# Group norm, frequency-domain gating with residual, second group norm, 3x3 convolution

A Trainium2 kernel in raw Bass, and a series of changes to it. Each change is traced through the code, then its result is given.

The kernel normalises `x`, quantises its absolute values, projects them onto low-frequency tables by matmul, and forms the 1x1 product kept in `value`. Eight trips of `triple` over three members each then run on all engines: PE makes fields, queries and mask transposes, ACT squares, takes roots and spreads the column maxima, DVE reduces maxima and applies the gain, and the Pool queue adds the residual and reloads tables. ACT and DVE gather statistics of the result, DVE finishes the second group norm, and the 3x3 convolution runs over 16-row strips with operands split into a high and a low part. SBUF is reused heavily, with many views of `scratch` and with `v_ring`, `xc`, `t_buf` and `v_buf` placed over the closed `front` tensors. Every hand-over between engines is a counted semaphore, and DVE's own dependent steps wait on `dve_step` or on another counted semaphore.

## The inputs

The reference program's inputs, by name, type and shape:

~~~text
x: float32 [1, 256, 96, 96]
L0_conv_Wq: float32 [256, 256]
L0_conv_bq: float32 [256]
L0_conv_Wk: float32 [256, 256]
L0_conv_bk: float32 [256]
L0_conv_Wv: float32 [256, 256]
L0_conv_bv: float32 [256]
L1_conv_weight_matrix: float32 [2304, 256]
~~~

## The kernel

This version passes the check below. Parts that the changes do not touch are left out, as marked.

~~~python
from contextlib import ExitStack
import numpy as np
import concourse.bass as bass
from concourse import mybir
ALU = mybir.AluOpType
ACT = mybir.ActivationFunctionType
AX = mybir.AxisListType
F32 = mybir.dt.float32
F32R = mybir.dt.float32r
BF16 = mybir.dt.bfloat16
U16 = mybir.dt.uint16
P = 128
C, H, W = 256, 96, 96
HALVES = C // P
PIX = H * W
TILES = PIX // P
CHUNK = 512
CHUNKS = PIX // CHUNK
CT = CHUNK // P
PAIRS = CHUNKS // 2
VLEAD = CHUNKS - PAIRS - 1
GROUPS = 32
GC = C // GROUPS
MODS = 8
NB = 25
RC = 3 * P
RT = RC // P
RCH = PIX // RC
TRIPLES = MODS
MEMBERS = RCH // TRIPLES
ROUND = 2.0 ** 23
LOADS = 6
LOADW = PIX // LOADS
EXT_FIRST = 4
ACT_LOADS = (1, 2, 3, 4)
EPS = 1e-5
SBLK = 32
SK = 3 * SBLK
NK = 3 * HALVES
POS = 6
WT = 4
CR = 16
TR = CR // WT
CCH = H // CR
CW = CR * W
XR = CR + 2
VS = 3
YS = 20
def frequency_tables():
    def f32r(a):
        b = a.astype(np.float32).view(np.uint32).astype(np.uint64)
        b = (b + 0x7FF + ((b >> 12) & 1)) & 0xFFFFF000
        return b.astype(np.uint32).view(np.float32)
    def bf16_bits(a):
        b = a.astype(np.float32).view(np.uint32).astype(np.uint64)
        return ((b + 0x7FFF + ((b >> 16) & 1)) >> 16).astype(np.uint16)
    def bf16_value(bits):
        return (bits.astype(np.uint32) << 16).view(np.float32).astype(np.float64)
    def basis(n):
        a = 2 * np.pi * np.arange(n) / n
        return np.stack([np.ones(n), np.cos(a), np.sin(a), np.cos(2 * a), np.sin(2 * a)])
# ... lines 62 to 70 left out
    def even(b):
        return np.stack([b[0], 2 * b[1], 2 * b[2], b[3], b[4]])
    def odd(b):
        z = np.zeros_like(b[0])
        return np.stack([z, z, z, -b[4], b[3]])
# ... lines 76 to 84 left out
def small_constants():
    out = np.zeros((P, 2 * P + SK), np.float32)
    out[:, :P] = np.eye(P)
    out[:, P:2 * P] = np.kron(np.eye(P // GC), np.full((GC, GC), 1.0 / GC))
    for a in range(3):
        for b in range(3):
            for r in range(NB):
                out[a * SBLK + r, 2 * P + b * SBLK + r] = 1.0
    return out
def past(value):
    return not isinstance(value, int) or value > 0
def peeled(eng, count, body):
    body(0, True)
    with eng.Fori(1, count) as i:
        body(i, False)
def alternating(eng, body, lo, hi):
    if lo == 0:
        body(0, 0, 0)
        body(1, 1, 0)
    if hi > max(lo, 1):
        with eng.Fori(max(lo, 1), hi) as j:
            body(2 * j, 0, j)
            body(2 * j + 1, 1, j)
def build(nc, x, wqT, bq, wvT, bv, wconv, forward, inverse, consts, out):
    ctx = ExitStack()
    with ctx:
        def sb(name, shape, dt=F32):
            return ctx.enter_context(nc.sbuf_tensor(name, shape, dt))
        def sem(name):
            return ctx.enter_context(nc.semaphore(name))
# ... lines 115 to 119 left out
        def fb(name, shape, dt=F32):
            return front.enter_context(nc.sbuf_tensor(name, shape, dt))
        with nc.sbuf_tensor("xn", [P, HALVES, PIX], F32) as xn:
            pass
        u_w = sb("u_w", [P, NK, POS, 2, C], F32R)
        region_w = fb("region_w", [P, NK * 3 * C])
        fwd_words = TILES * SK // 2
        fwd_u16 = region_w[:, 0:fwd_words].bitcast(U16)
        fwd_sb = region_w[:, 0:fwd_words].bitcast(BF16)
        raw = region_w[:, 0:NK * 3 * C].rearrange("p (n r o) -> p n r o", n=NK, r=3)
        bq_rows = region_w[:, fwd_words:fwd_words + C]
        bq_rest = region_w[:, fwd_words + C:fwd_words + 2 * C]
        sums_sb = region_w[:, fwd_words + 2 * C:fwd_words + 3 * C]
        scratch = fb("scratch", [P, 5632])
        level = scratch[:, 0:2048].rearrange("p (s a n) -> p s a n", s=2, a=HALVES)
        nearest = scratch[:, 2048:3072].bitcast(BF16).rearrange("p (s a n) -> p s a n", s=2, a=HALVES)
        whole = scratch[:, 3072:4096].bitcast(BF16).rearrange("p (s a n) -> p s a n", s=2, a=HALVES)
        qT = scratch[:, 4096:5120].bitcast(BF16).rearrange("p (s t c) -> p s t c", s=2, t=CT)
        wv_sb = scratch[:, 5120:5632].rearrange("p (a o) -> p a o", a=HALVES)
        table_ring = fb("table_ring", [SK, MEMBERS, 2, RC], F32R)
        sq_re = scratch[:, 0:HALVES * RC]
        sq_im = scratch[:, HALVES * RC:2 * HALVES * RC]
        fq = scratch[:, 2 * HALVES * RC:5 * HALVES * RC].rearrange("p (u a n) -> p u a n", u=MEMBERS, a=HALVES)
        x_ring = scratch[:, 5 * HALVES * RC:5 * HALVES * RC + 3 * RC].rearrange("p (u n) -> p u n", u=3)
        mask_rep = scratch[:, 5 * HALVES * RC + 3 * RC:5 * HALVES * RC + 4 * RC].rearrange(
            "p (d g k) -> p d g k", d=RT, k=MODS)
        w_sum = fb("w_sum", [P, 2, C])
        w_exact = fb("w_exact", [P, 4, C])
        class_max = fb("class_max", [P, MEMBERS, MODS, RT])
        column_max = fb("column_max", [P, MEMBERS * MODS, RT])
        wq_sb = fb("wq_sb", [P, HALVES, C])
        cst = fb("cst", [P, 2 * P + SK])
        ident, group_mean, stacker = cst[:, 0:P], cst[:, P:2 * P], cst[0:SK, 2 * P:2 * P + SK]
        ident_b = fb("ident_b", [P, P], BF16)
        ones_b = fb("ones_b", [SK, P], BF16)
        bq_parts = fb("bq_parts", [SK, C], BF16)
        bq_cast = fb("bq_cast", [SK, C], BF16)
        stacked = fb("stacked", [SK, C], F32R)
        bv_sb = fb("bv_sb", [P, HALVES])
        stats = fb("stats", [P, HALVES, RCH, 6])
        sums_x1 = stats[:, 1, RCH // 2:].rearrange("p (k n) s -> p k (n s)", k=3)
        shift = fb("shift", [P, 2])
        sums_x = fb("sums_x", [P, 3, len(ACT_LOADS)])
        mv = fb("mv", [P, HALVES, 2])
        gn_t = fb("gn_t", [P, 8, HALVES])
        ext = fb("ext", [P, 2, LOADS])
        qz = fb("qz", [P, 6, HALVES])
        front.close()
        v_ring = sb("v_ring", [P, VS, 2, TR, HALVES, W + 2], F32R)
        xc = sb("xc", [P, XR, HALVES, W])
        t_buf = sb("t_buf", [P, 2, TR, HALVES * W])
        v_buf = sb("v_buf", [P, 2, TR, HALVES * W])
        odd_b = sb("odd_b", [P, HALVES, TR, W])
        sum_b = sb("sum_b", [P, HALVES, TR, W])
        psum = ctx.enter_context(nc.psum_tensor("psum", [P, 8, CHUNK], F32))
        qT_ps = psum[:, 0:2].rearrange("p s n -> p (s n)").bitcast(BF16).rearrange(
            "p (s t c) -> p s t c", s=2, t=CT)
        v_ps = psum[:, 4:6]
        v_first_ps = [psum[:, 2 * c:2 * c + 2] for c in range(LOADW // CHUNK)]
        sums_ps = psum[:, 6]
        small_ps = psum[:, 7]
        field_ps = psum[:, 0:4, 0:RC].rearrange("p (f a) n -> p f a n", f=2)
        query_ps = psum[:, 4:4 + RT, 0:C]
        mask_ps = psum[:, 7, 0:RC]
        s_x = [[sem(f"x_in{a}_{i}") for i in range(LOADS)] for a in range(HALVES)]
        s_cst, s_wv, s_bias, s_fwd, s_wq = (sem(n) for n in (
            "cst_in", "wv_in", "bias_in", "fwd_in", "wq_in"))
        s_table = [sem(f"table_in{u}") for u in range(MEMBERS)]
        s_xr = [sem(f"x_again{u}") for u in range(3)]
        dve_step = sem("dve_step")
        s_prep, s_bq = sem("prep_done"), sem("bq_parts_step")
        s_ident = sem("bf16_identities")
        s_gps = sem("group_psum")
        s_gin = sem("group_in")
        s_var = sem("variance_ready")
        s_std = sem("std_ready")
        s_norm = sem("norm_ready")
        s_shift, s_sums = sem("shift_ready"), sem("shifted_sums")
        s_shift1, s_sums1 = sem("shift_ready_layer1"), sem("shifted_sums_layer1")
        s_xn = [sem("xn_ready0"), sem("xn_ready1")]
        s_ext = sem("extrema_ready")
        s_qz = sem("level_scale_ready")
        s_abs, s_level, s_near, s_quant = (sem(n) for n in (
            "abs_ready", "level_ready", "nearest_ready", "quantised"))
        s_T, s_qT, s_dft = sem("transposed"), sem("qT_ready"), sem("sums_added")
        s_v, s_vout = sem("v_product"), sem("v_ready")
        s_ssb, s_stack_ps, s_stack = (sem(n) for n in ("sums_copied", "sums_stacked_psum", "sums_stacked"))
        s_field, s_sq, s_pow, s_fq = (sem(n) for n in (
            "field_ready", "squares_ready", "power_ready", "fq_ready"))
        s_query, s_qmax = sem("query_ready"), sem("query_reduced")
        s_col, s_rep, s_mT = sem("column_max_step"), sem("mask_spread"), sem("mask_transposed")
        s_gain, s_x1, s_stat2 = sem("gained"), sem("x1_ready"), sem("x1_counted")
# ... lines 212 to 219 left out
        def weight(n, p):
            if p < 4:
                return w_exact[:, p]
            return raw[:, bass.ds(n, 1), (0, 2)[p - 4]].rearrange("p o c -> p (o c)")
        def weight_part(n, p, part):
            return u_w[:, bass.ds(n, 1), p, part].rearrange("p o c -> p (o c)")
        def member(i, j):
            return bass.ds((i + TRIPLES * j) * RC, RC)
        def transformed(p):
            return v_buf[:, p % 2].rearrange("p t (k w) -> p (t k) w", w=W)
        def split_part(p, part):
            return v_ring[:, p % VS, part, :, :, 1:W + 1].rearrange("p t k w -> p (t k) w")
        def product(p, m):
            return psum[:, (HALVES * p + m) % 6, 0:TR * W].rearrange("p (t w) -> p t w", w=W)
        @block.sync
        def _(sp):
# ... lines 236 to 249 left out
            for n in range(NK):
                used = -(-(n + 1) * 3 * C // (CT * SK // 2))
                if used > CHUNKS:
                    sp.wait_ge(s_bq, 8)
                    sp.wait_ge(s_stack_ps, 1)
                sp.wait_ge(s_dft, min(used, CHUNKS))
                sp.dma_start(raw[:, n], wconv.rearrange("(a p) (s r o) -> a p s r o", p=P, s=3, r=3)[n // 3, :, n % 3]
                             ).then_inc(s_raw[used > CHUNKS], 16)
            def x_again(i, first):
                for n in range(MEMBERS * HALVES):
                    j, a = n // HALVES, n % HALVES
                    if past(6 * i + n - 2):
                        sp.wait_ge(s_x1, 6 * i + n - 2)
                    sp.dma_start(x_ring[:, n % 3], x[a * P:(a + 1) * P, member(i, j)]).then_inc(s_xr[n % 3], 16)
            sp.wait_ge(s_v, 2 * CHUNKS)
            peeled(sp, TRIPLES, x_again)
            with sp.Fori(0, CCH) as i:
                sp.wait_ge(s_y, YS * i + YS)
                sp.dma_start(out.rearrange("(a p) n -> p a n", p=P)[:, :, bass.ds(i * CW, CW)],
                             value[:, :, bass.ds(i * CW, CW)]).then_inc(s_stored, 16)
            sp.wait_ge(s_stored, 16 * CCH)
        @block.gpsimd
        def _(pool):
            def table(i, j):
                pool.dma_start(table_ring[:, j], inverse[:, bass.ds(i + TRIPLES * j, 1)].rearrange(
                    "k o f n -> k (o f) n")).then_inc(s_table[j], 16)
# ... lines 276 to 282 left out
            for c in range(LOADS):
                v = xn[:, 0, c * LOADW:(c + 1) * LOADW]
                pool.tensor_scalar(v, v, rstd[:, 0, 0:1], nbias[:, 0, 0:1], ALU.mult, ALU.add).then_inc(s_xn[0], 1)
            def residual(i, j):
                for a in range(HALVES):
                    n = HALVES * j + a
                    pool.wait_ge(s_xr[n % 3], 16 * (2 * i + n // 3 + 1))
                    pool.wait_ge(s_gain, 6 * i + n + 1)
                    v = value[:, a, member(i, j)]
                    pool.tensor_tensor(v, v, x_ring[:, n % 3], ALU.add).then_inc(s_x1, 1)
            def weights_lo(n, j):
                for k, p in enumerate(((4, 5), (0, 1), (2, 3))[j]):
                    pool.wait_ge(s_whi, 6 * n + 2 * j + k + 1)
                    pool.tensor_tensor(weight_part(n, p, 1), weight(n, p), weight_part(n, p, 0).bitcast(F32),
                                       ALU.subtract).then_inc(s_wlo, 1)
            def triple(i, tables=True, before=True, unit=None):
                for j in range(MEMBERS):
                    if tables:
                        pool.wait_ge(s_field, 3 * i + j + 1)
                        table(i + 1, j)
                    if before:
                        residual(i - 1, j)
                    if unit is not None:
                        weights_lo(unit, j)
            pool.wait_ge(s_bias, 16 * 4)
            done = 0
            for part in range(3):
                rows = slice(part * SBLK, part * SBLK + 1)
                src = bq_rows if part == 0 else bq_rest
                pool.tensor_copy(bq_cast[:, :], src[0:SK, :]).then_inc(s_bq, 1)
                pool.wait_ge(s_bq, done + 1)
                pool.tensor_copy(bq_parts[rows, :], bq_cast[rows, :]).then_inc(s_bq, 1)
                pool.wait_ge(s_bq, done + 2)
                if part < 2:
                    pool.tensor_tensor(bq_rest[0:SK, :], src[0:SK, :], bq_cast[:, :], ALU.subtract).then_inc(s_bq, 1)
                    pool.wait_ge(s_bq, done + 3)
                done += 3
            triple(0, before=False, unit=0)
# ... lines 321 to 331 left out
        def _(act):
            def std(n, lo, hi):
                act.wait_ge(s_var, n)
                act.activation(gn_t[:, 4, lo:hi], gn_t[:, 3, lo:hi], ACT.Sqrt).then_inc(s_std, 1)
            def normalise(i):
                v = xn[:, 1, i * LOADW:(i + 1) * LOADW]
                act.activation(v, v, ACT.Identity, bias=nbias[:, 0, 1:2], scale=rstd[:, 0, 1:2]).then_inc(s_xn[1], 1)
            def shifted_sums():
                act.wait_ge(s_shift, 1)
                for n, i in enumerate(ACT_LOADS):
                    act.wait_ge(s_x[1][i], 16)
                    for k, func in enumerate((ACT.Identity, ACT.Square)):
                        act.activation(value[:, k, n * LOADW:(n + 1) * LOADW], xn[:, 1, i * LOADW:(i + 1) * LOADW],
                                       func, bias=shift[:, 0:1], accum_out=sums_x[:, k, n:n + 1]).then_inc(s_sums, 1)
            def absolute(c, slot):
                act.activation(level[:, slot], xn[:, :, bass.ds(c * CHUNK, CHUNK)], ACT.Abs).then_inc(s_abs, 1)
            def levels(c, slot, j, copy=True):
                if past(c - 1):
                    act.wait_ge(s_above, c - 1)
                if past(c - 1):
                    absolute(c, slot)
                act.wait_ge(s_abs, c + 1)
                for a in range(HALVES):
                    act.activation(level[:, slot, a], level[:, slot, a], ACT.Relu, bias=qz[:, 4, a:a + 1],
                                   scale=qz[:, 3, a:a + 1]).then_inc(s_level, 1)
                if copy:
                    v_copy(j + (VLEAD - 1), slot)
            def v_copy(c, m, banks=v_ps):
                act.wait_ge(s_v, 2 * c + m + 1)
                act.activation(value[:, m, bass.ds(c * CHUNK, CHUNK)], banks[:, m],
                               ACT.Identity, bias=bv_sb[:, m:m + 1]).then_inc(s_vout, 1)
            std(1, 0, 1)
            shifted_sums()
            std(2, 1, 2)
            act.wait_ge(s_norm, 2)
            act.wait_ge(s_bias, 16 * 4)
            act.wait_ge(s_sums, 2 * len(ACT_LOADS))
            for i in range(LOADS):
                normalise(i)
                if 1 <= i <= LOADW // CHUNK:
                    for m in range(HALVES):
                        v_copy(i - 1, m, v_first_ps[i - 1])
            with act.Fori(LOADW // CHUNK, VLEAD) as c:
                v_copy(c, 0)
                v_copy(c, 1)
            act.wait_ge(s_xn[0], LOADS)
            absolute(0, 0)
            absolute(1, 1)
            act.wait_ge(s_qz, 2)
            alternating(act, lambda c, slot, j: levels(c, slot, j, copy=False), 0, 1)
            alternating(act, levels, 1, PAIRS)
            v_copy(CHUNKS - 2, 0)
            v_copy(CHUNKS - 2, 1)
            v_copy(CHUNKS - 1, 0)
            def squares(i, j):
                n = 3 * i + j
                act.wait_ge(s_field, n + 1)
                if past(n):
                    act.wait_ge(s_pow, n)
                if past(2 * n - 10):
                    act.wait_ge(s_sums1, 2 * n - 10)
                act.activation(sq_im.rearrange("p (a n) -> p a n", a=HALVES), field_ps[:, 1], ACT.Square
                               ).then_inc(s_sq, 1)
                if past(n):
                    act.wait_ge(s_fq, n)
                act.activation(sq_re.rearrange("p (a n) -> p a n", a=HALVES), field_ps[:, 0], ACT.Square
                               ).then_inc(s_sq, 1)
            def root(i, j):
                n = 3 * i + j
                act.wait_ge(s_pow, n + 1)
                if past(3 * n - 6):
                    act.wait_ge(s_query, 3 * n - 6)
                act.activation(fq[:, j].rearrange("p a n -> p (a n)"), sq_re, ACT.Sqrt).then_inc(s_fq, 1)
            def spread(i, j):
                act.wait_ge(s_col, 5 * i + 5)
                if past(3 * i + j):
                    act.wait_ge(s_mT, 3 * i + j)
                src = column_max.rearrange("p (k j) (d g) -> p j d g k", j=MEMBERS, g=1)[:, j]
                act.activation(mask_rep, src.broadcast_to([P, RT, P // MODS, MODS]), ACT.Copy).then_inc(s_rep, 1)
            def weights_hi(n, j):
                if j > 0:
                    act.wait_ge(s_wexact, 6 * n + 2 * j + 2)
                for p in ((4, 5), (0, 1), (2, 3))[j]:
                    act.activation(weight_part(n, p, 0), weight(n, p), ACT.Copy).then_inc(s_whi, 1)
            def x1_sums(i, j):
                if not past(i) and j == 0:
                    act.wait_ge(s_shift1, 1)
                act.wait_ge(s_x1, 6 * i + 2 * j + 2)
                if past(6 * i + 2 * j):
                    act.wait_ge(s_sums1, 6 * i + 2 * j)
                for k, func in enumerate((ACT.Identity, ACT.Square)):
                    act.activation(sq_im[:, k * RC:(k + 1) * RC], value[:, 1, member(i, j)], func, bias=shift[:, 1:2],
                                   accum_out=sums_x1[:, k, bass.ds(i + TRIPLES * j, 1)]).then_inc(s_sums1, 1)
            def triple(i, query=True, before=True, unit=None):
                for j in range(MEMBERS):
                    if query:
                        squares(i, j)
                    if before and j > 0:
                        spread(i - 1, j - 1)
                    elif before and past(i - 1):
                        spread(i - 2, MEMBERS - 1)
                    if isinstance(i, int) and i == 0 and j == 0:
                        v_copy(CHUNKS - 1, 1)
                    if query:
                        root(i, j)
                    if unit is not None:
                        weights_hi(unit, j)
                    if before and j == MEMBERS - 1:
                        x1_sums(i - 1, 0)
                    elif before and past(i - 1):
                        x1_sums(i - 2, j + 1)
            act.wait_ge(s_raw[0], 4 * 16)
            triple(0, before=False, unit=0)
            triple(1, unit=1)
            act.wait_ge(s_raw[1], 2 * 16)
            with act.Fori(2, NK) as i:
                triple(i, unit=i)
            with act.Fori(NK, TRIPLES) as i:
                triple(i)
            triple(TRIPLES, query=False)
            spread(TRIPLES - 1, MEMBERS - 1)
            x1_sums(TRIPLES - 1, 1)
            x1_sums(TRIPLES - 1, 2)
            std(3, 0, 2)
            act.wait_ge(s_norm, 3)
            act.wait_ge(s_zero, 3)
            def rows(c, lo, n, halves=(0, 1)):
                for k in halves:
                    src = value[:, k, bass.ds(c * CW + (lo - 1) * W, n * W)]
                    act.activation(xc[:, lo:lo + n, k, :], src.rearrange("p (h w) -> p h w", w=W), ACT.Identity,
                                   bias=nbias[:, 1, k:k + 1], scale=rstd[:, 1, k:k + 1]).then_inc(s_xc, 1)
            def next_rows(c, last=False):
                act.wait_ge(s_vt, POS * c)
                act.activation(xc[:, 0:2], xc[:, CR:XR], ACT.Copy).then_inc(s_halo, 1)
                act.wait_ge(s_halo, c + 1)
                if last:
                    act.activation(xc[:, XR - 1], zeros[:, :, :], ACT.Copy).then_inc(s_halo, 1)
                rows(c, 2, CR - 1 if last else CR)
            def hi(c, p, first=False):
                q = POS * c + p
                act.wait_ge(s_vt, q + 1)
                if not (first and p < VS):
                    act.wait_ge(s_m, 2 * q - 2 * VS + 2)
                act.activation(split_part(p, 0), transformed(p), ACT.Copy).then_inc(s_hi, 1)
            def copy_product(i, p, first):
                for m in range(HALVES):
                    act.wait_ge(s_m, 2 * (POS * i + p) + m + 1)
                    if p == 3 or not first:
                        act.wait_ge(s_y, YS * i + (8 if p == 3 else 0))
                    act.activation(odd_b[:, m], product(p, m), ACT.Copy).then_inc(s_e, 1)
            def conv_copies(i, first=False, before_last=False, last=False):
                for p in range(POS):
                    if p in (2, 4):
                        copy_product(i, p - 1, first)
                    if p < POS - 2:
                        hi(i, p + 2, first)
                    elif not last:
                        hi(i + 1, p + 2 - POS)
                    if p == 2 and not last:
                        next_rows(i + 1, before_last)
            act.activation(xc[:, 0], zeros[:, :, :], ACT.Copy).then_inc(s_halo, 1)
# ... lines 493 to 501 left out
        def _(pe):
            def group_sums(n, lo, hi):
                pe.wait_ge(s_gin, 2 * n + 1)
                pe.matmul(small_ps[:, 8 * n:8 * n + hi - lo], group_mean, mv[:, lo:hi, 0],
                          start=True, stop=True).then_inc(s_gps, 1)
                pe.wait_ge(s_gin, 2 * n + 2)
                pe.matmul(small_ps[:, 8 * n + 4:8 * n + 4 + hi - lo], group_mean, gn_t[:, 2, lo:hi],
                          start=True, stop=True).then_inc(s_gps, 1)
# ... lines 510 to 524 left out
            def sums(c, slot, start=False, stop=False):
                pe.wait_ge(s_qT, c + 1)
                for t in range(CT):
                    last = pe.matmul(sums_ps[0:SK, 0:C], fwd_sb[:, bass.ds((c * CT + t) * SK, SK)],
                                     qT[:, slot, t], start=start and t == 0, stop=stop and t == CT - 1)
                last.then_inc(s_dft, 1)
            def v_half(c, m):
                pe.wait_ge(s_vout, 2 * c + m - 1)
                for k in range(HALVES):
                    last = pe.matmul(v_ps[:, m], wv_sb[:, k, m * P:(m + 1) * P],
                                     xn[:, k, bass.ds(c * CHUNK, CHUNK)], start=k == 0, stop=k == HALVES - 1)
                last.then_inc(s_v, 1)
            pe.wait_ge(s_cst, 16)
            group_sums(0, 0, 1)
            def v_term(c, m, k):
                return pe.matmul(v_first_ps[c][:, m], wv_sb[:, k, m * P:(m + 1) * P],
                                 xn[:, k, c * CHUNK:(c + 1) * CHUNK], start=k == 0, stop=k == HALVES - 1)
# ... lines 542 to 551 left out
            pe.wait_ge(s_xn[0], LOADS)
            pe.wait_ge(s_xn[1], -(-VLEAD * CHUNK // LOADW))
            with pe.Fori(LOADW // CHUNK, VLEAD) as c:
                v_half(c, 0)
# ... lines 556 to 564 left out
            def fields(i, j):
                n = 3 * i + j
                pe.wait_ge(s_table[j], 16 * (i + 1))
                for part in (1, 0):
                    if past(2 * n - part):
                        pe.wait_ge(s_sq, 2 * n - part)
                    for a in range(HALVES):
                        last = pe.matmul(field_ps[:, part, a], stacked[:, a * P:(a + 1) * P],
                                         table_ring[:, j, part], start=True, stop=True)
                last.then_inc(s_field, 1)
            def query(i, j):
                n = 3 * i + j
                pe.wait_ge(s_fq, n + 1)
                for d in range(RT):
                    if past(3 * n + d - 2):
                        pe.wait_ge(s_qmax, 3 * n + d - 2)
                    for a in range(HALVES):
                        pe.matmul(query_ps[:, d], fq[:, j, a, d * P:(d + 1) * P], wq_sb[:, a, :],
                                  start=a == 0, stop=False)
                    pe.matmul(query_ps[:, d], ones_b[:, :], bq_parts[:, :], start=False, stop=True
                              ).then_inc(s_query, 1)
            def mask_transposes(i, j):
                pe.wait_ge(s_rep, 3 * i + j + 1)
                if past(6 * i + 2 * j):
                    pe.wait_ge(s_gain, 6 * i + 2 * j)
                for d in range(RT):
                    last = pe.transpose(mask_ps[:, d * P:(d + 1) * P],
                                        mask_rep[:, d].rearrange("p g k -> p (g k)"), ident)
                last.then_inc(s_mT, 1)
            def triple(i, last=False, before=True):
                for j in range(MEMBERS):
                    if j < MEMBERS - 1:
                        fields(i, j + 1)
                    elif not last:
                        fields(i + 1, 0)
                    if isinstance(i, int) and i == 0 and j == 0:
                        pe.wait_ge(s_vout, 2 * CHUNKS)
                    query(i, j)
                    if before:
                        mask_transposes(i - 1, j)
# ... lines 605 to 616 left out
            group_sums(2, 0, 2)
            def conv(i, first):
                for p in range(POS):
                    pe.wait_ge(s_lo, POS * i + p + 1)
                    for m in range(HALVES):
                        if p in (3, 5):
                            pe.wait_ge(s_sd, 8 * i + (3 if p == 3 else 7) + m)
                        elif p == 4:
                            pe.wait_ge(s_e, 4 * i + m + 1)
                        elif p == 0 and not first:
                            pe.wait_ge(s_e, 4 * i - 1 + m)
                        elif not first:
                            pe.wait_ge(s_y, YS * i - (3 if p == 1 else 1) + m)
                        for n in range(NK):
                            for j, (wl, vl) in enumerate(((0, 0), (0, 1), (1, 0))):
# ... lines 632 to 635 left out
                        last.then_inc(s_m, 1)
            pe.wait_ge(s_wlo, POS * NK)
            peeled(pe, CCH, conv)
        @block.vector
        def _(dve):
            steps = [0]
            def step(ins):
                steps[0] += 1
                ins.then_inc(dve_step, 1)
                dve.wait_ge(dve_step, steps[0])
            def group_norm(layer, n, lo, hi, parts):
# ... lines 647 to 668 left out
                dve.scalar_tensor_tensor(nbias[:, layer, lo:hi], row[1], -1.0, rstd[:, layer, lo:hi],
                                         ALU.mult, ALU.mult).then_inc(s_norm, 1)
            def load_stats(a, i, at):
                dve.wait_ge(s_x[a][i], 16)
                for j in range(LOADW // CHUNK):
                    ins = dve.bn_stats(stats[:, a, at + j],
                                       xn[:, a, i * LOADW + j * CHUNK:i * LOADW + (j + 1) * CHUNK])
                return ins
            tuples = stats[:, 1].rearrange("p c (h s) -> p (c h) s", s=3)
            act_tuples = tuples[:, 12:12 + len(ACT_LOADS)]
            def act_stats(layer, sums, dst, count):
                step(dve.tensor_scalar(sums[:, 2], sums[:, 0], 1.0 / count, None, ALU.mult))
                dve.tensor_scalar(dst[:, :, 1], sums[:, 2], shift[:, layer:layer + 1], None, ALU.subtract
                                  ).then_inc(dve_step, 1)
                steps[0] += 1
                step(dve.scalar_tensor_tensor(sums[:, 2], sums[:, 2], -1.0, sums[:, 0], ALU.mult, ALU.mult))
                step(dve.tensor_tensor(dst[:, :, 2], sums[:, 1], sums[:, 2], ALU.add))
            def extrema_of(a, c):
                dve.wait_ge(s_xn[a], c + 1)
                for j, op in enumerate((ALU.max, ALU.min)):
                    dve.tensor_reduce(ext[:, j, bass.ds(c, 1)], xn[:, a, bass.ds(c * LOADW, LOADW)], AX.X, op,
                                      apply_absolute_value=True).then_inc(s_ext, 1)
            def level_scale(a):
                dve.wait_ge(s_ext, 2 * LOADS * (a + 1))
                z = [qz[:, j, a:a + 1] for j in range(6)]
                step(dve.tensor_reduce(z[0], ext[:, 0, 0:LOADS], AX.X, ALU.max))
                step(dve.tensor_reduce(z[1], ext[:, 1, 0:LOADS], AX.X, ALU.min))
                step(dve.tensor_tensor(z[2], z[0], z[1], ALU.subtract))
                step(dve.reciprocal(z[5], z[2]))
                step(dve.tensor_scalar(z[3], z[5], 255.0 * (1.0 + 2.0 ** -22), None, ALU.mult))
                dve.scalar_tensor_tensor(z[4], z[1], -1.0, z[3], ALU.mult, ALU.mult).then_inc(s_qz, 1)
            def flat(t):
                return t.rearrange("p a n -> p (a n)")
            def quantise(c, slot, j):
                dve.wait_ge(s_level, 2 * c + 2)
                if past(c - 1):
                    dve.wait_ge(s_T, c - 1)
                near, out_ = flat(nearest[:, slot]), flat(whole[:, slot])
                dve.tensor_scalar(near, flat(level[:, slot]), ROUND, -ROUND, ALU.add, ALU.add).then_inc(s_near, 1)
                dve.wait_ge(s_near, c + 1)
                dve.tensor_tensor(out_, flat(level[:, slot]), near, ALU.is_lt).then_inc(s_above, 1)
                if past(c):
                    copy_tiles(c - 1, 1 - slot)
                dve.wait_ge(s_above, c + 1)
                dve.tensor_tensor(out_, near, out_, ALU.subtract).then_inc(s_quant, 1)
            def copy_tiles(c, slot):
                dve.wait_ge(s_T, c + 1)
                if past(c - 1):
                    dve.wait_ge(s_dft, c - 1)
                dve.tensor_copy(qT[:, slot], qT_ps[:, slot]).then_inc(s_qT, 1)
# ... lines 719 to 724 left out
            step(load_stats(1, 0, 0))
            dve.tensor_scalar(shift[:, 0:1], stats[:, 1, 0, 1:2], -1.0, None, ALU.mult).then_inc(s_shift, 1)
            dve.tensor_copy(ident_b[:, :], ident).then_inc(s_ident, 1)
            dve.wait_ge(s_shift, 1)
# ... lines 729 to 749 left out
            def power(c):
                dve.wait_ge(s_sq, 2 * c + 2)
                dve.tensor_tensor(sq_re, sq_re, sq_im, ALU.add).then_inc(s_pow, 1)
            def weights(n, part):
                g = [raw[:, bass.ds(n, 1), k].rearrange("p o c -> p (o c)") for k in range(3)]
                a, b = w_sum[:, 0], w_sum[:, 1]
                if part == 0:
                    if past(n):
                        dve.wait_ge(s_wexact, 6 * n)
                    dve.tensor_tensor(a, g[0], g[2], ALU.add).then_inc(s_wexact, 1)
                    dve.scalar_tensor_tensor(b, g[2], 4.0, g[0], ALU.mult, ALU.add).then_inc(s_wexact, 1)
                    return
                if part == 1:
# ... lines 763 to 767 left out
                else:
                    if past(n):
                        dve.wait_ge(s_wlo, 6 * n)
                    for p, factor in ((2, 2.0), (3, -2.0)):
                        dve.scalar_tensor_tensor(w_exact[:, p], g[1], factor, b, ALU.mult, ALU.add
                                                 ).then_inc(s_wexact, 1)
            def query_max(i, j):
                n = 3 * i + j
                if past(5 * i):
                    dve.wait_ge(s_col, 5 * i)
                for d in range(RT):
                    dve.wait_ge(s_query, 3 * n + d + 1)
                    dve.tensor_reduce(class_max[:, j, :, d], query_ps[:, d].rearrange("p (c k) -> p k c", k=MODS),
                                      AX.X, ALU.max).then_inc(s_qmax, 1)
            def columns_of_two(i):
                dve.wait_ge(s_qmax, 9 * i + 9)
                if past(3 * i):
                    dve.wait_ge(s_rep, 3 * i)
                for lo, hi, src in ((1, MODS, slice(0, MODS - 1)), (0, 1, slice(MODS - 1, MODS))):
                    dve.tensor_tensor(column_max[:, lo:hi], class_max[:, 0, lo:hi], class_max[:, 1, src], ALU.max
                                      ).then_inc(s_col, 1)
            def columns_of_three(i):
                dve.wait_ge(s_col, 5 * i + 2)
                for lo, hi, src in ((2, MODS, slice(0, MODS - 2)), (0, 2, slice(MODS - 2, MODS))):
                    dve.tensor_tensor(column_max[:, lo:hi], column_max[:, lo:hi], class_max[:, 2, src], ALU.max
                                      ).then_inc(s_col, 1)
            def columns_again(i):
                dve.wait_ge(s_col, 5 * i + 4)
                copies = column_max[:, MODS:].rearrange("p (b s) d -> p b (s d)", b=MEMBERS - 1)
                dve.tensor_copy(copies, column_max[:, 0:MODS].rearrange("p (b s) d -> p b (s d)", b=1).broadcast_to(
                    [P, MEMBERS - 1, MODS * RT])).then_inc(s_col, 1)
            def gain(i, j, a):
                v = value[:, a, member(i, j)]
                dve.scalar_tensor_tensor(v, mask_ps, 1.0, v, ALU.add, ALU.mult).then_inc(s_gain, 1)
            def x1_stats(i, j):
                dve.wait_ge(s_x1, 6 * i + 2 * j + 1)
                dve.bn_stats(stats[:, 0, bass.ds(i + TRIPLES * j, 1)].rearrange("p o s -> p (o s)"),
                             value[:, 0, member(i, j)]).then_inc(s_stat2, 1)
                if not past(i) and j == 0:
                    dve.wait_ge(s_x1, 2)
                    first = gn_t[:, 0:3, :].rearrange("p a b -> p (a b)")
                    step(dve.bn_stats(first, value[:, 1, 0:RC]))
                    dve.tensor_scalar(shift[:, 1:2], first[:, 1:2], -1.0, None, ALU.mult
                                      ).then_inc(s_shift1, 1)
            def triple(i, query=True, last=False, before=True, unit=None, next_unit=None):
                for j in range(MEMBERS):
                    maxima = query and j == MEMBERS - 1
                    if query and not (last and maxima):
                        power(3 * i + j + 1)
                    if query:
                        query_max(i, j)
                    if before:
                        dve.wait_ge(s_mT, 3 * (i - 1) + j + 1)
                        gain(i - 1, j, 0)
                    if maxima:
                        columns_of_two(i)
                    if before:
                        gain(i - 1, j, 1)
                    if maxima:
                        columns_of_three(i)
                    if j == 0 and unit is not None:
                        weights(unit, 2)
                    elif maxima and next_unit is not None:
                        weights(next_unit, 0)
                    if maxima:
                        columns_again(i)
                    if maxima and next_unit is not None:
                        weights(next_unit, 1)
                    if before and j > 0:
                        x1_stats(i - 1, j - 1)
                    elif before and past(i - 1):
                        x1_stats(i - 2, MEMBERS - 1)
            step(dve.memset(tuples[:, 0:RCH, 0], float(RC)))
            power(0)
            dve.wait_ge(s_raw[0], 4 * 16)
            weights(0, 0)
            weights(0, 1)
            triple(0, before=False, unit=0, next_unit=1)
            triple(1, unit=1, next_unit=2)
            dve.wait_ge(s_raw[1], 2 * 16)
# ... lines 848 to 855 left out
            dve.wait_ge(s_shift1, 1)
            dve.wait_ge(s_sums1, 2 * RCH)
            act_stats(1, sums_x1, tuples[:, 0:RCH], RC)
            dve.wait_ge(s_stat2, RCH)
            group_norm(1, 2, 0, 2, (RCH, RCH // 2))
            def transform(c, p):
# ... lines 862 to 869 left out
                if p == 0:
                    dve.scalar_tensor_tensor(t1, d[2], -4.0, d[4], ALU.mult, ALU.add).then_inc(s_t, 1)
                    dve.scalar_tensor_tensor(t2, d[1], -4.0, d[3], ALU.mult, ALU.add).then_inc(s_t, 1)
                elif p == 2:
                    dve.tensor_tensor(t1, d[4], d[2], ALU.subtract).then_inc(s_t, 1)
                    dve.tensor_tensor(t2, d[3], d[1], ALU.subtract).then_inc(s_t, 1)
                elif p == 4:
                    dve.scalar_tensor_tensor(t1, d[2], -5.0, d[4], ALU.mult, ALU.add).then_inc(s_t, 1)
                elif p == 5:
                    dve.scalar_tensor_tensor(t2, d[3], -5.0, d[5], ALU.mult, ALU.add).then_inc(s_t, 1)
                dve.wait_ge(s_t, POS * c + steps)
                if not (first and p < 2):
# ... lines 882 to 891 left out
            def split(c, p):
                dve.wait_ge(s_hi, POS * c + p + 1)
                dve.tensor_tensor(split_part(p, 1), transformed(p), split_part(p, 0).bitcast(F32), ALU.subtract
                                  ).then_inc(s_lo, 1)
            def out_rows(i, m, j, n=1):
                v = value[:, m, bass.ds(i * CW, CW)].rearrange("p (t j w) -> p j t w", j=WT, w=W)
                return v[:, j:j + 2 * n - 1:2]
            def add(i, m, j, term, factor):
                dst = out_rows(i, m, j).rearrange("p j t w -> p (j t) w")
                dve.scalar_tensor_tensor(dst, term, factor, dst, ALU.mult, ALU.add).then_inc(s_y, 1)
            def take(i, p, first=False):
                if p in (1, 3):
                    base = 8 * i + (0 if p == 1 else 4)
                    for m in range(HALVES):
                        dve.wait_ge(s_e, 4 * i + (p - 1) + m + 1)
                        if not (first and p == 1):
                            dve.wait_ge(s_y, YS * i + (0 if p == 1 else 8))
                        dve.tensor_tensor(sum_b[:, m], product(p - 1, m), odd_b[:, m], ALU.add
                                          ).then_inc(s_sd, 1)
# ... lines 911 to 927 left out
                elif p in (4, 5):
                    for m in range(HALVES):
                        dve.wait_ge(s_m, 2 * (POS * i + p) + m + 1)
                        dve.wait_ge(s_y, YS * i + 16)
                        add(i, m, 0 if p == 4 else 3, product(p, m), 0.25 if p == 4 else 1.0)
            def conv_steps(i, first=False, last=False):
                for p in range(POS):
                    if p < 3:
# ... lines 936 to 961 left out
def kernel(x, L0_conv_Wq, L0_conv_bq, L0_conv_Wk, L0_conv_bk, L0_conv_Wv, L0_conv_bv, L1_conv_weight_matrix):
# ... lines 963 to 979 left out
    aps = {n: nc.dram_tensor(n, a.shape, mybir.dt.from_np(a.dtype), kind="ExternalInput").ap()
           for n, a in arrays.items()}
    out = nc.dram_tensor("out", (C, PIX), F32, kind="ExternalOutput").ap()
# ... lines 983 to 986 left out
~~~

## The check

Each version is built for the chip and then run in the instruction-level simulator with its race detector on. The run must end, and the outputs must be finite and agree with the reference within bounds. A version can fail by a data race (a PSUM bank conflict among them), a semaphore race, a deadlock, NaN or inf, wrong values, a read of memory that it has not written, or a refusal by the build. The simulator fills memory that was never written with NaN and refuses most reads of bytes that still belong to an earlier tile.

## Change 1, to the kernel above

~~~diff
--- before.py
+++ after.py
@@ -805,9 +805,8 @@
                              value[:, 0, member(i, j)]).then_inc(s_stat2, 1)
                 if not past(i) and j == 0:
                     dve.wait_ge(s_x1, 2)
-                    first = gn_t[:, 0:3, :].rearrange("p a b -> p (a b)")
-                    step(dve.bn_stats(first, value[:, 1, 0:RC]))
-                    dve.tensor_scalar(shift[:, 1:2], first[:, 1:2], -1.0, None, ALU.mult
+                    step(dve.bn_stats(stats[:, 1, RCH - 1], value[:, 1, 0:RC]))
+                    dve.tensor_scalar(shift[:, 1:2], stats[:, 1, RCH - 1, 1:2], -1.0, None, ALU.mult
                                       ).then_inc(s_shift1, 1)
             def triple(i, query=True, last=False, before=True, unit=None, next_unit=None):
                 for j in range(MEMBERS):
~~~

The change writes the `bn_stats` result behind the second-layer `shift` into `stats[:, 1, RCH - 1]` instead of `gn_t`. Two things are to be checked: whether `stats[:, 1, RCH - 1]` overlaps only entries of `sums_x1` and `tuples` that hold no live value then, and whether `act_stats` first writes that part of `sums_x1` only after the `shift[:, 1:2]` computation has read it.

`stats` holds 24 entries of six words per half. `sums_x1` cuts entries 12 to 23 of half 1 into three rows: row 0 is 12 to 15, row 1 is 16 to 19, row 2 is 20 to 23, so entry `RCH - 1` = 23 is the last six words of row 2. `x1_sums` enumerates two functions, so its `accum_out` writes only rows 0 and 1. `tuples[:, 0:RCH]`, which the memset and `act_stats` fill, is 24 tuples of three words, which are entries 0 to 11. Entry 23 holds nothing live.

The VectorE page of the Trainium skill says that program order alone does not make a same-engine read-after-write safe. Here `step(...)` waits for the `bn_stats` before `tensor_scalar` reads word 1 of the entry, and that reader increments `s_shift1` when it completes.

Row 2 is next written by `sums[:, 2]` inside `act_stats(1, sums_x1, ...)`. DVE passes `dve.wait_ge(s_shift1, 1)` before that call, so the read is finished and `shift[:, 1:2]` is unaffected.

Verdict: it passes the check.

Result: the version passed the check.

## Change 2, to the kernel above

This one passes the check and is taken as given; a later change starts from it.

~~~diff
--- before.py
+++ after.py
@@ -388,8 +388,6 @@
                 act.wait_ge(s_field, n + 1)
                 if past(n):
                     act.wait_ge(s_pow, n)
-                if past(2 * n - 10):
-                    act.wait_ge(s_sums1, 2 * n - 10)
                 act.activation(sq_im.rearrange("p (a n) -> p a n", a=HALVES), field_ps[:, 1], ACT.Square
                                ).then_inc(s_sq, 1)
                 if past(n):
@@ -401,6 +399,8 @@
                 act.wait_ge(s_pow, n + 1)
                 if past(3 * n - 6):
                     act.wait_ge(s_query, 3 * n - 6)
+                if past(2 * n - 10):
+                    act.wait_ge(s_sums1, 2 * n - 10)
                 act.activation(fq[:, j].rearrange("p a n -> p (a n)"), sq_re, ACT.Sqrt).then_inc(s_fq, 1)
             def spread(i, j):
                 act.wait_ge(s_col, 5 * i + 5)
@@ -417,10 +417,12 @@
                 if not past(i) and j == 0:
                     act.wait_ge(s_shift1, 1)
                 act.wait_ge(s_x1, 6 * i + 2 * j + 2)
+                done = 9 * i + 3 * j + 12
+                act.wait_ge(s_query, min(done, TILES) if isinstance(i, int) else done)
                 if past(6 * i + 2 * j):
                     act.wait_ge(s_sums1, 6 * i + 2 * j)
                 for k, func in enumerate((ACT.Identity, ACT.Square)):
-                    act.activation(sq_im[:, k * RC:(k + 1) * RC], value[:, 1, member(i, j)], func, bias=shift[:, 1:2],
+                    act.activation(fq[:, j, k], value[:, 1, member(i, j)], func, bias=shift[:, 1:2],
                                    accum_out=sums_x1[:, k, bass.ds(i + TRIPLES * j, 1)]).then_inc(s_sums1, 1)
             def triple(i, query=True, before=True, unit=None):
                 for j in range(MEMBERS):
@@ -432,26 +434,25 @@
                         spread(i - 2, MEMBERS - 1)
                     if isinstance(i, int) and i == 0 and j == 0:
                         v_copy(CHUNKS - 1, 1)
+                    if before and past(i - 1):
+                        x1_sums(i - 2, j)
                     if query:
                         root(i, j)
                     if unit is not None:
                         weights_hi(unit, j)
-                    if before and j == MEMBERS - 1:
-                        x1_sums(i - 1, 0)
-                    elif before and past(i - 1):
-                        x1_sums(i - 2, j + 1)
             act.wait_ge(s_raw[0], 4 * 16)
             triple(0, before=False, unit=0)
             triple(1, unit=1)
             act.wait_ge(s_raw[1], 2 * 16)
-            with act.Fori(2, NK) as i:
+            triple(2, unit=2)
+            with act.Fori(3, NK) as i:
                 triple(i, unit=i)
             with act.Fori(NK, TRIPLES) as i:
                 triple(i)
             triple(TRIPLES, query=False)
             spread(TRIPLES - 1, MEMBERS - 1)
-            x1_sums(TRIPLES - 1, 1)
-            x1_sums(TRIPLES - 1, 2)
+            for j in range(MEMBERS):
+                x1_sums(TRIPLES - 1, j)
             std(3, 0, 2)
             act.wait_ge(s_norm, 3)
             act.wait_ge(s_zero, 3)
~~~

## Change 3, to the kernel above

~~~diff
--- before.py
+++ after.py
@@ -157,8 +157,8 @@
         stacked = fb("stacked", [SK, C], F32R)
         bv_sb = fb("bv_sb", [P, HALVES])
         stats = fb("stats", [P, HALVES, RCH, 6])
-        sums_x1 = stats[:, 1, RCH // 2:].rearrange("p (k n) s -> p k (n s)", k=3)
         shift = fb("shift", [P, 2])
+        sums_x1 = scratch[:, 5632 - 3 * RCH:5632].rearrange("p (k n) -> p k n", k=3)
         sums_x = fb("sums_x", [P, 3, len(ACT_LOADS)])
         mv = fb("mv", [P, HALVES, 2])
         gn_t = fb("gn_t", [P, 8, HALVES])
~~~

The change moves `sums_x1` from the second half of `stats[:, 1]` to the last `3 * RCH` columns of `scratch`. Two things are to be checked: whether every matmul read of `wv_sb` is ordered before the first `accum_out` write to `sums_x1`, and whether those columns stay untouched by `mask_rep`, `v_buf` and other users of that memory until `act_stats` has read them.

`wv_sb` is `scratch[:, 5120:5632]`, and `sums_x1` takes words 5560 to 5631, inside its second half. PE reads `wv_sb` in `v_term` and `v_half`, and 18 chunks of two halves count `s_v` up to 36. `v_copy(CHUNKS - 1, 1)`, in ACT's `triple(0)`, waits for 2 * 17 + 1 + 1 = 36. The TensorE page of the Trainium skill says that matmuls complete in program order, so 36 covers all reads. The first `accum_out`, in `x1_sums(0, 0)`, is issued later on ACT, in `triple(1, unit=1)`.

Within `scratch`, `fq` ends at word 3840, `x_ring` at 4992 and `mask_rep` at 5376, all below 5560. After `front.close()`, counted from the start of `region_w`, `sums_x1` lies at 4608 + 5560 = 10168 to 10239. `v_ring`, `xc` and `t_buf` take 4704 + 3456 + 1536 = 9696 words, so only `v_buf`, 9696 to 11231, covers it. DVE's `transform` and `split` come after `act_stats`, whose final `step` waits for all its instructions. ACT's convolution work waits for `s_norm` of 3, which DVE raises after `act_stats`.

Verdict: it passes the check.

Result: the version passed the check.

## Change 4, on top of change 2

~~~diff
--- before.py
+++ after.py
@@ -444,8 +444,7 @@
             triple(0, before=False, unit=0)
             triple(1, unit=1)
             act.wait_ge(s_raw[1], 2 * 16)
-            triple(2, unit=2)
-            with act.Fori(3, NK) as i:
+            with act.Fori(2, NK) as i:
                 triple(i, unit=i)
             with act.Fori(NK, TRIPLES) as i:
                 triple(i)
~~~

The change drops the separate `triple(2, unit=2)` on ACT and starts the `act.Fori` loop at 2. Two things are to be checked: whether the first `x1_sums` read of `shift[:, 1:2]` is ordered after the DVE write that increments `s_shift1`, and whether the `s_x1`, `s_query` and `s_sums1` waits at loop index 2 are reachable and match those of the unrolled call.

In `x1_sums` the wait `act.wait_ge(s_shift1, 1)` is emitted only under `if not past(i) and j == 0`, and `past` returns true for anything that is not a Python int. In the version it starts from, `triple(2, unit=2)` passes the int 0, so the wait is built. Inside `act.Fori(2, NK)` the argument `i - 2` is a loop expression, so it is not. `triple(1, unit=1)` makes no `x1_sums` call and the tail calls use 6 and 7, so ACT never waits for `s_shift1`.

The other counts at index 2 are `s_x1` 2 and `s_query` 12, as in the unrolled call, and an `s_sums1` wait for 0, which always passes. None covers the write. `s_x1` of 2 needs nothing on DVE past `gain(0, 0, 0)` and `gain(0, 0, 1)`; `s_query` of 12 is `query(1, 0)`; `squares(2, 0)` saw `s_pow` of 6, which is `power(5)`. On DVE all of these precede `x1_stats(0, 0)`, which writes `shift[:, 1:2]`. Nor does that write wait for the two activations of `x1_sums(0, 0)`. The read as `bias=shift[:, 1:2]` and the DVE write are therefore unordered: a data race.

Verdict: it fails with a data race.

Result: the version failed with a data race.

~~~text
RaceCondition: Single-core race (core 0)
WRITE(shift) without proper synchronization with prior op READ(shift) which is Activation instruction #143, but this WRITE is only synchronized with Activation instructions through #135.
Prior Instruction I-805 : ACT Activation out=[dt.float32@scratch_set+1920:[[5632, 128], [1, 384]], dt.float32@stats_set:R[Activation_tmp_803][[288, 128], [1, 1]]] in=[dt.float32@value_set:R[Activation_tmp_790][[18432, 128], [1, 384]], dt.float32@shift_set+1:[[2, 128], [1, 1]], 1, 0] func=ActivationFunctionType.Square  update:S[shifted_sums_layer1]++1
[cut]
~~~
